# A change to a kernel

A Trainium2 kernel in raw Bass. Each change is traced through the code before it is run; then its result is given, and at the end why.

## The inputs

From the reference program:

~~~python
kernel_name = 'mk_gnn_resnorm_d2_gnn_r8_94ab34'
~~~

The reference program's inputs, by name, type and shape:

~~~text
x: float32 [6250, 128]
src: int32 [100000]
dst: int32 [100000]
edge_type_32: int32 [100000]
edge_weight1: float32 [100000, 1]
L0_gnn_weight: float32 [8, 128, 128]
L0_gnn_w_comp: float32 [32, 8]
L0_gnn_loop_weight: float32 [128, 128]
L0_gnn_h_bias: float32 [128]
L1_gnn_theta_w: float32 [128, 128]
L1_gnn_phi_w: float32 [128, 128]
L1_gnn_fc1_w: float32 [128, 128]
L1_gnn_bn0_g: float32 [128]
L1_gnn_bn0_b: float32 [128]
L1_gnn_bn1_g: float32 [128]
L1_gnn_bn1_b: float32 [128]
~~~

## The kernel

This version passes the check below. Parts that the changes do not touch are left out, as marked.

~~~python
from contextlib import ExitStack
import concourse.bass as bass
from concourse import mybir
P = 128
F32 = mybir.dt.float32
BF16 = mybir.dt.bfloat16
I32 = mybir.dt.int32
ALU = mybir.AluOpType
ACT = mybir.ActivationFunctionType
AX = mybir.AxisListType
EPS = 1e-5
D = 128
TILE = 128
TPC = 4
CHUNK = TILE * TPC
CPG = 4
TPG = TPC * CPG
TPP = TPG // 2
GROUP = CHUNK * CPG
TNODES = 128
TNODES_BITS = 7
WIN = 80
TWIN = 24
WPB = 4
TPR = 8
ROW = TPR * TILE
SPAN = 1 << 13
def take(eng, sem, n=1):
    eng.wait_ge(sem, n)
    eng.sem_inc(sem, -n)
def flat(ap):
    return ap.rearrange("p a b -> p (a b)")
# ... lines 33 to 37 left out
def gnn_kernel(nc, x, src, dst, etype, norm, weight, w_comp, loop_w, h_bias,
               theta, phi, fc1, g0, b0, g1, b1, out):
    N = x.shape[0]
    E = src.shape[0]
    R, B = w_comp.shape
    NW = (N + TNODES - 1) // TNODES
    NXW = (N + WIN - 1) // WIN
    NTW = (N + TWIN - 1) // TWIN
    LASTN = N - (NW - 1) * TNODES
    NBU = (NW + WPB - 1) // WPB
    NWP = NBU * WPB
    NG = (E + GROUP - 1) // GROUP
    NCH = NG * CPG
    NT = NG * TPG
    NR = NT // TPR
    FULLR = E // ROW
    LEDGE = E % ROW
    WHOLE = FULLR // 32 * 32
    NC = (NR + TPC - 1) // TPC
    LASTC = E - (NCH - 1) * CHUNK
    ZW = B * TWIN
    EVEN, ODD = NG - NG // 2, NG // 2
    assert NG % 2 == 1 and NBU % 2 == 1 and NW % 2 == 1
    assert 0 < LASTC <= CHUNK and NR * TPR == NT and FULLR == NR - 1 == WHOLE + 1 and LEDGE and NW > (NBU - 1) * WPB
    assert TPC * TPR == 2 * TPG and NC == NG // 2 + 1 and NR == (NC - 1) * TPC + 2
    assert TPC * R == P and NW == NG
    ctx = ExitStack()
    def sb(name, shape, dt=F32):
        return ctx.enter_context(nc.sbuf_tensor(name, shape, dt))
    def sem(name):
        return ctx.enter_context(nc.semaphore(name))
    with ctx:
        atab = nc.dram_tensor("atab", [NWP * TNODES, 3 * D], BF16, kind="Internal").ap()
        btab = nc.dram_tensor("btab", [NWP * TNODES, D], F32, kind="Internal").ap()
        digits_d = nc.dram_tensor("digits_d", [2, NT * TILE], BF16, kind="Internal").ap()
        bounds_d = nc.dram_tensor("bounds_d", [NR, TPR // TPC], I32, kind="Internal").ap()
        firsts_d = nc.dram_tensor("firsts_d", [NR, TPR], I32, kind="Internal").ap()
        reaches_d = nc.dram_tensor("reaches_d", [NR, TPR], I32, kind="Internal").ap()
        wide_d = nc.dram_tensor("wide_d", [NR, 1], I32, kind="Internal").ap()
        spill = nc.dram_tensor("spill", [NG, P, GROUP], F32, kind="Internal").ap()
        X = sb("X", [P, NWP, D])
        ACC = sb("ACC", [P, NWP * TNODES])
        iota_w = sb("iota_w", [P, TNODES])
# ... lines 81 to 84 left out
        ident = sb("ident", [P, P])
# ... lines 86 to 102 left out
        G = sb("G", [P, 2, TPG, D])
# ... lines 104 to 106 left out
        oh_lo = sb("oh_lo", [P, 2, TPC, TNODES], BF16)
        oh_hi = sb("oh_hi", [P, 2, TPC, NW], BF16)
        small = sb("small", [P, 64])
        theta_s = sb("theta_s", [P, D])
# ... lines 111 to 116 stand in the diff
        diag = sb("diag", [P, D])
        diag_t = sb("diag_t", [P, D])
        loop_s = sb("loop_s", [P, D])
        bn_in = sb("bn_in", [P, 5])
        stats = sb("stats", [P, NCH, 6])
        ln_st = sb("ln_st", [P, NWP, 6])
        ln_mv = sb("ln_mv", [P, NWP, 2])
        ln_r = sb("ln_r", [P, NWP])
        rcnt = sb("rcnt", [P, NWP])
        xn = sb("xn", [P, 2, WPB * D])
        xT = sb("xT", [P, 2, WPB * D])
        bst = sb("bst", [P, 2, WPB * D])
        resid = sb("resid", [P, WPB * D])
# ... lines 130 to 137 left out
        R2 = part(CPG * CHUNK).rearrange("p (s q d) -> p s q d", s=CPG, q=TPC)
        oh3 = part(GROUP)
        digits = oh3[0:2, :].bitcast(BF16).rearrange("p (s n) -> p s n", s=2)
        oh3 = oh3[:, 0:CPG * TPC * WIN].rearrange("p (s q n) -> p s q n", s=CPG, q=TPC)
        ast = part(WPB * 3 * D).bitcast(BF16).rearrange("p (s w a d) -> p s w a d", s=2, w=WPB, a=3)
# ... lines 143 to 148 stand in the diff
        soh = part(2 * TPP * ZW).rearrange("p (s t k n) -> p s t k n", s=2, t=TPP, k=B)
        zs = part(2 * TPP * ZW).rearrange("p (s t k n) -> p s t k n", s=2, t=TPP, k=B)
# ... lines 151 to 154 left out
        rel_oh = part(ROW // 2).bitcast(BF16)
        wbd = part(TPC * B)
        wbd_r = part(TPC * B)
# ... lines 158 to 163 stand in the diff
        r_src, r_dst = (rows(xf, k, I32) for k in range(2))
        r_nrm, f_src, f_rel0, f_rel = (rows(xf, k) for k in range(2, 6))
# ... lines 166 to 168 left out
        dig_hi, dig_lo = (bst[0:NR, k, :].bitcast(BF16).rearrange("p (b e) -> p b e", b=TPR) for k in range(2))
# ... lines 170 to 175 left out
        c_min, c_max, c_base = (part(CPR)[0:NR, :] for _ in range(3))
        c_ext = part(2 * CPR)[0:NR, :].bitcast(I32)
# ... lines 178 to 187 stand in the diff
        wts_in = sem("wts_in")
        dve_self = sem("dve_self")
        act_self = sem("act_self")
# ... lines 191 to 197 left out
        typ_in = sem("typ_in")
        typ_free = sem("typ_free")
        rel_oh_ready = sem("rel_oh_ready")
        coef_ps = sem("coef_ps")
        rows_used = sem("rows_used")
# ... lines 203 to 207 left out
        wide_ready = sem("wide_ready")
        rows_T = sem("rows_T")
# ... lines 210 to 216 stand in the diff
        loop_done = sem("loop_done")
        x_gathered = [sem(f"x_gathered{i}") for i in range(2 * CPG)]
        soh_ready = sem("soh_ready")
        soh_free = sem("soh_free")
# ... lines 221 to 227 stand in the diff
        gathered = [sem(f"gathered{i}") for i in range(2 * CPG)]
        g_free = sem("g_free")
# ... lines 230 to 235 left out
        added = sem("added")
# ... lines 237 to 239 left out
        accw_ready = sem("accw_ready")
        accw_ps = sem("accw_ps")
        sums_turned = sem("sums_turned")
# ... lines 243 to 262 stand in the diff
        aw_free = sem("aw_free")
        awx_in = sem("awx_in")
# ... lines 265 to 293 left out
        def reached(eng, name, s, value):
            eng.wait_ge(s, value)
            eng.sem_inc(ticks[name], 1)
        def by_pairs(eng, n, body):
            body(0, 0, 0)
            body(1, 1, 0)
            with eng.Fori(1, n // 2) as i:
# ... lines 301 to 306 stand in the diff
            return isinstance(i, int) and i == n - 1
        def after(g, h, use, k):
            if k + 1 < CPG:
                return g, h, use, k + 1
            if last(g, NG):
# ... lines 312 to 337 left out
        def win(t, w):
            return t[:, bass.ds(w, 1), :].rearrange("p o d -> p (o d)")
        block = ctx.enter_context(nc.Block())
        @block.sync
        def _(sp):
            sp.wait_ge(pads_set, 3)
            norm_v = norm.rearrange("e o -> (e o)")
            for name, vec, r in (("src", src, r_src), ("dst", dst, r_dst), ("norm", norm_v, r_nrm)):
                to = r.rearrange("p b e -> p (b e)")
                for p0, n, m in ((0, WHOLE, ROW), (WHOLE, 1, ROW), (FULLR, 1, LEDGE)):
                    sp.dma_start(to[p0:p0 + n, 0:m],
                                 vec[p0 * ROW:p0 * ROW + n * m].rearrange("(p e) -> p e", p=n)).then_inc(edges_in[name], 16)
            def load_types(c, row_lengths):
                for q, m in enumerate(row_lengths):
                    row = etype[bass.ds((c * TPC + q) * ROW, m)].rearrange("(o e) -> o e", o=1).to_broadcast([R, m])
                    sp.dma_start(typ_i[q * R:(q + 1) * R, 0:m], row).then_inc(typ_in, 16)
# ... lines 354 to 357 left out
            sp.dma_start(basis, weight.rearrange("b d f -> d b f")).then_inc(wts_in, 16)
            for a, t in ((loop_s, loop_w), (theta_s, theta), (phi_s, phi), (fc1_s, fc1)):
                sp.dma_start(a[:, :], t).then_inc(wts_in, 16)
            for k, v in enumerate((g0, b0, g1, b1, h_bias)):
                sp.dma_start(bn_in[:, k:k + 1], v.rearrange("(f o) -> f o", o=1)).then_inc(wts_in, 16)
# ... lines 363 to 370 left out
                sp.dma_start(to[:, :], of.rearrange("(o b) c -> o (b c)", o=1)).then_inc(bnd_in, 16)
            sp.wait_ge(setup_out, 3)
# ... lines 373 to 400 stand in the diff
            def load_windows(g, h, use):
                for k in range(CPG):
                    if k == CPG // 2 and not last(g, NG):
# ... lines 404 to 407 left out
                    sp.dma_start(aw[0:WIN, k, :, :].rearrange("p a d -> p (a d)"), atab[bass.ds(base, WIN), :]).then_inc(aw_in[k], 16)
                    def further(i):
                        take(sp, awx_free)
                        at_w = nc.s_assert_within(base + i * WIN, 0, N - 1, skip_runtime_bounds_check_because="no window starts past the greatest dst")
                        sp.dma_start(awx[0:WIN].rearrange("p a d -> p (a d)"), atab[bass.ds(at_w, WIN), :]).then_inc(awx_in, 16)
# ... lines 413 to 417 left out
            def load_e(g, h, use):
                take(sp, st_free)
                sp.dma_start(stage[:, h, :], spill[bass.ds(g, 1), :, :].rearrange("o p n -> (o p) n")).then_inc(st_in[h], 16)
# ... lines 421 to 424 left out
            def store_out(u, s, use):
                take(sp, res_ready)
                r = xn[:, s, :].rearrange("p (w d) -> p w d", w=WPB)
                if last(u, NBU):
                    full = NW - 1 - WPB * u
                    if full:
                        sp.dma_start(out[u * WPB * TNODES:(NW - 1) * TNODES, :].rearrange("(w p) d -> p w d", p=P),
                                     r[:, 0:full, :]).then_inc(res_out[s], 16)
                    sp.dma_start(out[(NW - 1) * TNODES:N, :], r[0:LASTN, full, :]).then_inc(res_out[s], 16)
                    sp.wait_ge(res_out[s], 16 * (use + 1 + (full > 0)))
# ... lines 435 to 438 left out
            sp.wait_ge(res_out[1], 16 * (NBU // 2))
        @block.gpsimd
        def _(pool):
            nc.gpsimd.memset(ones[:, :], 1.0).then_inc(const_done, 1)
            nc.gpsimd.memset(onesb[:, :], 1.0).then_inc(const_done, 1)
            nc.gpsimd.memset(ident[:, :], 0.0).then_inc(const_done, 1)
# ... lines 445 to 465 left out
            def gathers(rows_of):
                def one(g, h, use):
                    take(pool, ix_ready)
                    for k in range(CPG):
                        take(pool, g_free)
                        for q in range(TPC):
                            t = TPC * k + q
                            nc.gpsimd.indirect_dma_start(
                                out=G[:, h, t, :], out_offset=None, in_=rows_of,
# ... lines 475 to 485 stand in the diff
            def one_hots(g, h, use):
                nc.gpsimd.tensor_copy(dst_g[:, h, :], dstT[:, bass.ds(TPG * g, TPG)]).then_inc(pool_self, 1)
                take(pool, pool_self)
                for k in range(CPG):
                    take(pool, oh_free)
                    for q in range(TPC):
                        t = TPC * k + q
                        ins = nc.gpsimd.tensor_scalar(oh3[:, k, q, :], iota_w[:, 0:WIN], dst_g[:, h, t:t + 1], None, ALU.is_equal)
                    ins.then_inc(oh_ready, 1)
            by_pairs(pool, NG, one_hots)
        @block.tensor
        def _(pe):
            pe.wait_ge(const_done, 9)
            arrays = iter(range(6))
            def to_columns(f):
# ... lines 501 to 503 left out
                for b in range(TPR):
                    mm = pe.transpose(PS[:, 2 + 2 * (k % 3) + b // 4, (b % 4) * NR:(b % 4 + 1) * NR], f[:, b, :], ident[0:NR, 0:NR])
                mm.then_inc(rows_T, 1)
# ... lines 507 to 515 left out
            pe.wait_ge(wts_in, 16 * 10)
            pe.wait_ge(cols_ready, 6)
            for k, a in enumerate((theta_s, phi_s, fc1_s)):
                mm = pe.transpose(PS[:, 6, k * D:(k + 1) * D], a[:, :], ident[:, :])
            mm.then_inc(wT_ps, 1)
            pe.wait_ge(coef_consts, 1)
            def look_up_coef():
                take(pe, rel_oh_ready)
                for b in range(TPR):
                    for a in range(3):
                        mm = pe.matmul(PS[:, 4, 2 * P + b * TPC * B:2 * P + (b + 1) * TPC * B], rel_oh[:, b * TILE:(b + 1) * TILE],
                                       wbd_p[:, a, :], start=(a == 0), stop=(a == 2), skip_group_check=True)
# ... lines 528 to 533 stand in the diff
                for c in range(2):
                    k = 2 * p + c
                    reached(pe, "pe", x_gathered[CPG * h + k], 16 * TPC * (use + 1))
                    take(pe, z_copied)
                    for q in range(TPC):
                        mm = pe.matmul(PS[:, 2 * c + q // 2, (q % 2) * ZW:(q % 2 + 1) * ZW], G[:, h, TPC * k + q, :],
                                       soh[:, p, TPC * c + q, :, :].rearrange("p k n -> p (k n)"), start=True, stop=True)
                    mm.then_inc(z_ready, 1)
            def basis_product(p, coef_too):
# ... lines 543 to 545 left out
                for b in range(B):
                    mm = pe.matmul(PS[:, 4 + p, 0:TPP * TWIN], basis[:, b, :], zs[:, p, :, b, :],
                                   start=(b == 0), stop=(b == B - 1), skip_group_check=True)
                mm.then_inc(seg_ready, 1)
            def add_messages(wide_tiles):
                def one(g, h, use):
# ... lines 552 to 555 left out
                    def tile(j, reach):
                        def further(i):
# ... lines 558 to 560 left out
                            for b in range(B):
                                mm = pe.matmul(PS[:, 6, ZW:ZW + TWIN], basis[:, b, :], zsx[:, b, :], start=(b == 0), stop=(b == B - 1))
                            mm.then_inc(segx_ready, 1)
                        further_windows(pe, reach, further)
                    if wide_tiles:
                        tile_windows(pe, g, tile, whole_group)
# ... lines 567 to 579 stand in the diff
            by_width(pe, add_messages)
            def turn_sums(u, s, use):
                take(pe, accw_ready)
                take(pe, accw_used)
# ... lines 584 to 603 stand in the diff
                take(pe, d_free)
                pe.matmul(PS[:, k % 2, :], onesb[0:2, :], digits[:, h, k * CHUNK:(k + 1) * CHUNK],
                          start=True, stop=True).then_inc(d_ready, 1)
            def edge_features(g, h, use):
                for k in range(CPG):
# ... lines 609 to 619 left out
                    for a in range(3):
                        mm = pe.matmul(PS[:, 2 + k % 2, :], aw[0:WIN, k, a, :], ohT[0:WIN, k % 2, :],
                                       start=False, stop=(a == 2), skip_group_check=True)
                    mm.then_inc(look_done, 1)
                    take(pe, cnt_oh)
                    for q in range(TPC):
                        mm = pe.matmul(PS[:, 7, 0:NW], oh_lo[:, k % 2, q, :], oh_hi[:, k % 2, q, :],
                                       start=(isinstance(g, int) and g == 0 and k == 0 and q == 0),
                                       stop=(last(g, NG) and k == CPG - 1 and q == TPC - 1), skip_group_check=True)
                    mm.then_inc(cnt_done, 1)
                    def further(i):
# ... lines 631 to 635 left out
                        mm.then_inc(lookx_done, 1)
# ... lines 637 to 651 left out
            def second_again(g, h, use, k):
# ... lines 653 to 661 left out
                mm.then_inc(y_ready, 1)
            def sum_edges(g, h, use):
                for k in range(CPG):
# ... lines 665 to 672 left out
                    for q in range(TPC):
                        mm = pe.matmul(PS[:, 4 + k % 2, 0:WIN], R2[:, k, q, :], oh3[:, k, q, :],
                                       start=(q == 0), stop=(q == TPC - 1))
                    mm.then_inc(seg_ready, 1)
                    def further(i):
                        take(pe, ohx_ready)
                        for q in range(TPC):
                            mm = pe.matmul(PS[:, 6, 0:WIN], R2[:, k, q, :], ohx[:, q, :],
                                           start=(q == 0), stop=(q == TPC - 1))
                        mm.then_inc(segx_ready, 1)
# ... lines 683 to 689 left out
        def _(act):
            act.wait_ge(const_done, 9)
            act.wait_ge(edges_in["src"], 48)
            act.activation(f_src, r_src, ACT.Copy).then_inc(src_rows, 1)
            def columns(k, to):
                act.wait_ge(rows_T, k + 1)
                at_b = 2 + 2 * (k % 3)
                act.activation(to[:, 0:NT].rearrange("p (r a b) -> p a b r", a=2, b=TPR // 2), PS[:, at_b:at_b + 2, 0:TPR // 2 * NR].rearrange("p a (b r) -> p a b r", r=NR), ACT.Copy).then_inc(cols_ready, 1)
            columns(0, srcT)
            for k, to in enumerate((dst0T, normT, dstT, hiT, loT)):
# ... lines 700 to 709 stand in the diff
                    act.sem_inc(g_free, 1)
                    if c == 1:
                        act.sem_inc(soh_free, 1)
                    act.activation(zs[:, p, TPC * c:TPC * (c + 1), :, :].rearrange("p (a q) k n -> p a (q k n)", a=2),
# ... lines 714 to 746 stand in the diff
            act.sem_inc(e_free, 2)
            def store_e(g, h, use):
                if not first_use(use):
                    reached(act, "act", stored[h], 16 * use)
                    take(act, e_measured)
                for k in range(CPG):
                    take(act, e_ready)
                    act.activation(stage[:, h, k * CHUNK:(k + 1) * CHUNK], PS[:, 2 + k % 2, :],
                                   ACT.Copy).then_inc(act_self, 1)
# ... lines 756 to 758 left out
                act.dma_start(spill[bass.ds(g, 1), :, :].rearrange("o p n -> (o p) n"), stage[:, h, :]).then_inc(stored[h], 16)
                if not isinstance(g, int) or g + 2 < NG:
                    take(act, ix_free)
                    act.activation(ix[:, h, :], srcT[:, bass.ds((g + 2) * TPG, TPG)], ACT.Copy).then_inc(ix_ready, 1)
# ... lines 763 to 772 left out
            def deviation(at):
                take(act, bn_var)
                act.activation(small[:, at + 3:at + 4], small[:, at + 2:at + 3], ACT.Sqrt).then_inc(bn_sd, 1)
            deviation(0)
            act.wait_ge(bn0_ready, 1)
            def relu_e(g, h, use):
                reached(act, "act", st_in[h], 16 * (use + 1))
                take(act, hot_free)
                act.activation(hot[:, h, :], stage[:, h, :], ACT.Relu, bias=small[:, 6:7],
                               scale=small[:, 5:6]).then_inc(hot_ready, 1)
# ... lines 783 to 785 left out
            def relu_e_again(g, h, use, k):
# ... lines 787 to 789 left out
                act.activation(hot[:, h, c], stage[:, h, c], ACT.Relu, bias=small[:, 6:7],
                               scale=small[:, 5:6]).then_inc(hot_ready, 1)
            def relu_e2(g, h, use):
                for k in range(CPG):
                    if not last(g, NG):
# ... lines 795 to 797 left out
                    act.activation(R2[:, k, :, :].rearrange("p q d -> p (q d)"), PS[:, k, :],
                                   ACT.Relu).then_inc(r2_ready, 1)
# ... lines 800 to 806 stand in the diff
        def _(dve):
            def step(ins):
                ins.then_inc(dve_self, 1)
                take(dve, dve_self)
            for r, fill in ((r_src, 0), (r_dst, -1), (r_nrm, 0.0)):
# ... lines 812 to 817 stand in the diff
            dve.wait_ge(edges_in["dst"], 48)
            step(dve.tensor_copy(f_dst, r_dst))
            step(dve.tensor_scalar(f_min, f_dst, 0.0, float(1 << 13), ALU.is_lt, ALU.mult))
            step(dve.tensor_tensor(f_min, f_min, f_dst, ALU.add))
            step(dve.tensor_reduce(t_min, f_min, AX.X, ALU.min))
            step(dve.tensor_reduce(t_max, f_dst, AX.X, ALU.max))
# ... lines 824 to 877 left out
            dve.sem_inc(rows_used, 1)
            dve.sem_inc(wT_done, 1)
            step(dve.tensor_copy(steps0, iota_w[:, 0:TWIN]))
            def one_hot_types():
                take(dve, typ_in, 16 * TPC)
                step(dve.tensor_scalar(rel_oh, typ_i, rel_col[:, :], None, ALU.is_equal))
                dve.sem_inc(typ_free, 1)
# ... lines 885 to 898 left out
            def add_sums(g, k, bank):
# ... lines 900 to 905 left out
                dve.tensor_tensor(acc, acc, PS[:, bank + k % 2, 0:WIN], ALU.add).then_inc(added, 1)
                def further(i):
# ... lines 908 to 915 left out
                    dve.tensor_tensor(accx, accx, PS[:, bank + 2, 0:WIN], ALU.add).then_inc(added, 1)
                further_windows(dve, reach, further)
            coefs = coef.rearrange("p t k -> p (t k)")
            def scaled_hot(g, p, j):
# ... lines 920 to 923 left out
                if j == TPP - 1:
                    ins.then_inc(soh_ready, 1)
            def add_tile(at, p, t):
                acc = ACC[:, bass.ds(at, TWIN)]
                take(dve, added)
                dve.tensor_tensor(acc, acc, PS[:, 4 + p, t * TWIN:(t + 1) * TWIN], ALU.add).then_inc(added, 1)
            def add_messages(wide_tiles):
                def tile(g, h):
                    def one(j, reach):
                        t = TPG * g + j
                        def further(i):
# ... lines 935 to 946 left out
                            dve.sem_inc(added, 1)
                        further_windows(dve, reach, further)
                    return one
                def half(g, h, use, p):
# ... lines 951 to 967 left out
                    if not first:
                        take(dve, added)
                        dve.sem_inc(added, 1)
                        dve.sem_inc(seg_free, 1)
                def one(g, h, use):
                    if wide_tiles:
                        tile_windows(dve, g, tile(g, h), lambda: take(dve, group_in))
                    half(g, h, use, 0)
                    half(g, h, use, 1)
# ... lines 977 to 983 stand in the diff
                by_pairs(dve, NG, one)
                starts = firsts_of(dve, TPG * NG - TPP, TPP)
# ... lines 986 to 988 left out
            for p in range(2):
# ... lines 990 to 995 stand in the diff
            dve.sem_inc(added, 1)
# ... lines 997 to 1003 stand in the diff
            def layer_norm_stats():
                dve.drain()
                m0, m1, v0, v1 = ln_st[:, :, 1], ln_st[:, :, 4], ln_st[:, :, 2], ln_st[:, :, 5]
                step(dve.tensor_tensor(ln_mv[:, :, 0], m0, m1, ALU.add))
                step(dve.tensor_scalar(ln_mv[:, :, 0], ln_mv[:, :, 0], 0.5, None, ALU.mult))
                step(dve.tensor_tensor(ln_mv[:, :, 1], m0, m1, ALU.subtract))
                step(dve.tensor_scalar(ln_mv[:, :, 1], ln_mv[:, :, 1], 0.5, None, ALU.mult))
                step(dve.tensor_tensor(ln_mv[:, :, 1], ln_mv[:, :, 1], ln_mv[:, :, 1], ALU.mult))
                step(dve.tensor_tensor(ln_r[:, :], v0, v1, ALU.add))
                step(dve.scalar_tensor_tensor(out=ln_mv[:, :, 1], in0=ln_r[:, :], scalar=1.0 / D, in1=ln_mv[:, :, 1],
                                              op0=ALU.mult, op1=ALU.add))
                step(dve.tensor_scalar(ln_mv[:, :, 1], ln_mv[:, :, 1], EPS, None, ALU.add))
                dve.sem_inc(var_ready, 1)
                take(dve, sd_ready)
                step(dve.reciprocal(ln_r[:, :], ln_r[:, :]))
            def normalise(u, s):
                for w in range(WPB):
                    v = u * WPB + w
                    ins = dve.tensor_scalar(xn[:, s, w * D:(w + 1) * D], win(X, v), ln_mv[:, bass.ds(v, 1), 0],
# ... lines 1023 to 1062 stand in the diff
                tiles = bass.ds(TPG * g + TPC * k, TPC)
                take(dve, cnt_done)
                dve.tensor_tensor(oh_lo[:, k % 2, :, :], over(steps_lo, TPC, TNODES), each(loT[:, tiles], TNODES), ALU.is_equal)
                dve.tensor_tensor(oh_hi[:, k % 2, :, :], over(steps_hi, TPC, NW), each(hiT[:, tiles], NW),
# ... lines 1067 to 1075 left out
            def first_moments(g, h, k):
                c = CPG * g + k
                take(dve, e_copied)
                cols = LASTC if last(c, NCH) else CHUNK
# ... lines 1080 to 1124 left out
            def second_moments(g, h, use):
                for k in range(CPG):
# ... lines 1127 to 1129 left out
                    dve.bn_stats(win(stats, c), PS[:, CPG * h + k, 0:cols]).then_inc(e2_free, 1)
# ... lines 1131 to 1159 left out
            dve.sem_inc(added, 1)
# ... lines 1161 to 1197 left out
~~~

## The check

Each version is built for the chip and then run in the instruction-level simulator with its race detector on. The run must end, and the outputs must be finite and agree with the reference within bounds. A version can fail by a data race, a semaphore race, a deadlock, NaN or inf, wrong values, a read of memory that it has not written, or a refusal by the build. The simulator fills memory that was never written with NaN and refuses most reads of bytes that still belong to an earlier tile.

## Change 1, to the kernel above

~~~diff
--- before.py
+++ after.py
@@ -111,6 +111,9 @@
         phi_s = sb("phi_s", [P, D])
         fc1_s = sb("fc1_s", [P, D])
         thph = sb("thph", [P, 2 * D])
+        center = sb("center", [P, D])
+        ctab = sb("ctab", [P, 3 * D])
+        ssq = sb("ssq", [P, NWP])
         fc1T = sb("fc1T", [P, D])
         fc1sT = sb("fc1sT", [P, D])
         shift3 = sb("shift3", [96, TPC, D], BF16)
@@ -143,6 +146,7 @@
         aw = part(CPG * 3 * D // 2).bitcast(BF16).rearrange("p (s a d) -> p s a d", s=CPG, a=3)
         dst_g = part(2 * TPG).rearrange("p (s t) -> p s t", s=2)
         awx = part(3 * D // 2).bitcast(BF16).rearrange("p (a d) -> p a d", a=3)
+        square = R2[:, 0:2, :, :]
         hot = G[:, :, :, :].rearrange("p s t d -> p s (t d)")
         at[0] = 0
         coef = part(NC * TPC * TPR * B).rearrange("p (t k) -> p t k", k=B)
@@ -158,6 +162,7 @@
         wbd_p = part(3 * TPC * B // 2).bitcast(BF16).rearrange("p (a n) -> p a n", a=3)
         p_int = part(2).bitcast(I32)
         xf, accf = flat(X[:, :, :]), ACC[:, :]
+        XT = xf
         def rows(of, k, dt=F32):
             v = of[0:NR, ROW * k:ROW * (k + 1)]
             return (v if dt is F32 else v.bitcast(dt)).rearrange("p (b e) -> p b e", b=TPR)
@@ -178,10 +183,11 @@
         c_win = part(CPR)[0:NR, :].bitcast(I32)
         PS = ctx.enter_context(nc.psum_tensor("PS", [P, 8, 512], F32))
         steps0 = PS[:, 6, 2 * P:2 * P + TWIN]
-        steps_lo, steps_hi = PS[:, 5, 0:TNODES], PS[:, 5, TNODES:TNODES + NW]
+        steps_lo, steps_hi = PS[:, 6, 0:TNODES], PS[:, 6, TNODES:TNODES + NW]
         const_done = sem("const_done")
         pads_set = sem("pads_set")
-        x_in = sem("x_in")
+        x_in = [sem("x_in0"), sem("x_in1")]
+        xw_free = sem("xw_free")
         edges_in = {v: sem(f"{v}_rows_in") for v in ("src", "dst", "norm")}
         wcomp_in = sem("wcomp_in")
         wbd_zero = sem("wbd_zero")
@@ -210,7 +216,6 @@
         cols_ready = sem("cols_ready")
         wT_ps = sem("wT_ps")
         wT_done = sem("wT_done")
-        xwin_ready = sem("xwin_ready")
         xwT_ps = sem("xwT_ps")
         xwT_ready = sem("xwT_ready")
         loop_ps = sem("loop_ps")
@@ -221,7 +226,6 @@
         z_ready = sem("z_ready")
         z_copied = sem("z_copied")
         zx_ready = sem("zx_ready")
-        sums_done = sem("sums_done")
         zx_copied = sem("zx_copied")
         ix_ready = sem("ix_ready")
         ix_free = sem("ix_free")
@@ -243,20 +247,20 @@
         accw_used = sem("accw_used")
         var_ready = sem("var_ready")
         sd_ready = sem("sd_ready")
-        xn_ready = sem("xn_ready")
-        xn_kept = sem("xn_kept")
-        xn_free = sem("xn_free")
-        nT_ps = sem("nT_ps")
-        nT_ready = sem("nT_ready")
+        cw_ps = sem("cw_ps")
+        xres_ready = sem("xres_ready")
+        cb_ps = sem("cb_ps")
+        cb_free = sem("cb_free")
+        squares_ready = sem("squares_ready")
+        r_ready = sem("r_ready")
         a_ps = sem("a_ps")
-        b_ps = sem("b_ps")
-        b_copied = sem("b_copied")
-        a_split = sem("a_split")
+        a_free = sem("a_free")
+        as_ready = sem("as_ready")
+        as_free = sem("as_free")
         ast_ready = sem("ast_ready")
         bst_ready = sem("bst_ready")
         ast_out = [sem("ast_out0"), sem("ast_out1")]
         bst_out = [sem("bst_out0"), sem("bst_out1")]
-        tabs_done = sem("tabs_done")
         dig_in = [sem("dig_in0"), sem("dig_in1")]
         dig_free = sem("dig_free")
         aw_in = [sem(f"aw_in{k}") for k in range(CPG)]
@@ -301,6 +305,8 @@
                 body(2 * i, 0, i)
                 body(2 * i + 1, 1, i)
             body(n - 1, 0, n // 2)
+        def windows_of(u):
+            return range(NW - WPB * u + 1 if last(u, NBU) else WPB)
         def first_use(use):
             return isinstance(use, int) and use == 0
         def last(i, n):
@@ -373,28 +379,41 @@
             for k, dg in enumerate((dig_hi, dig_lo)):
                 sp.dma_start(digits_d[k, :].rearrange("(p b e) -> p b e", p=NR, e=TILE), dg).then_inc(rows_out, 16)
             sp.wait_ge(rows_out, 16 * 6)
-            sp.wait_ge(rows_used, 1)
-            sp.dma_start(X[:, 0:NW - 1, :], x[0:(NW - 1) * TNODES, :].rearrange("(w p) d -> p w d", p=P)).then_inc(x_in, 16)
-            sp.dma_start(X[0:LASTN, NW - 1, :], x[(NW - 1) * TNODES:N, :]).then_inc(x_in, 16)
-            with sp.Fori(1, NC - 1) as c:
-                take(sp, typ_free)
-                load_types(c, [ROW] * TPC)
-            take(sp, typ_free)
-            load_types(NC - 1, [ROW, LEDGE])
-            sp.sem_inc(typ_in, 2 * 16)
-            def store_tables(u, s, use):
-                rows_u = bass.ds(u * (WPB * TNODES), WPB * TNODES)
-                take(sp, bst_ready)
-                sp.dma_start(btab[rows_u, :].rearrange("(w p) d -> p w d", p=P),
-                             bst[:, s, :].rearrange("p (w d) -> p w d", w=WPB)).then_inc(bst_out[s], 16)
+            def first_pass(g, h, use):
+                take(sp, xw_free)
+                if last(g, NG):
+                    sp.dma_start(xn[0:LASTN, h, 0:D], x[(NW - 1) * TNODES:N, :]).then_inc(x_in[h], 16)
+                else:
+                    sp.dma_start(xn[:, h, 0:D], x[bass.ds(g * TNODES, TNODES), :]).then_inc(x_in[h], 16)
+                    if h == 0:
+                        take(sp, typ_free)
+                        if last(use + 1, NC):
+                            load_types(NC - 1, [ROW, LEDGE])
+                            sp.sem_inc(typ_in, 2 * 16)
+                        else:
+                            load_types(use + 1, [ROW] * TPC)
+            sp.sem_inc(xw_free, 2)
+            first_pass(0, 0, 0)
+            first_pass(1, 1, 0)
+            with sp.Fori(1, NG // 2 - 1) as i:
+                first_pass(2 * i, 0, i)
+                first_pass(2 * i + 1, 1, i)
+            for g in range(NG - 3, NG):
+                first_pass(g, g % 2, g // 2)
+            def store_b(u, s, use):
+                n = len(windows_of(u))
+                take(sp, bst_ready, 2)
+                sp.dma_start(btab[bass.ds(u * (WPB * TNODES), n * TNODES), :].rearrange("(w p) d -> p w d", p=P),
+                             bst[:, s, 0:n * D].rearrange("p (w d) -> p w d", w=n)).then_inc(bst_out[s], 16)
+            by_pairs(sp, NBU, store_b)
+            def store_a(u, s, use):
+                n = len(windows_of(u))
                 take(sp, ast_ready)
-                sp.dma_start(atab[rows_u, :].rearrange("(w p) n -> p w n", p=P),
-                             ast[:, s, :, :, :].rearrange("p w a d -> p w (a d)")).then_inc(ast_out[s], 16)
-            by_pairs(sp, NBU, store_tables)
-            for o in (ast_out, bst_out):
-                sp.wait_ge(o[0], 16 * (NBU - NBU // 2))
-                sp.wait_ge(o[1], 16 * (NBU // 2))
-            sp.sem_inc(tabs_done, 1)
+                sp.dma_start(atab[bass.ds(u * (WPB * TNODES), n * TNODES), :].rearrange("(w p) n -> p w n", p=P),
+                             ast[:, s, 0:n, :, :].rearrange("p w a d -> p w (a d)")).then_inc(ast_out[s], 16)
+            by_pairs(sp, NBU, store_a)
+            sp.wait_ge(ast_out[0], 16 * (NBU - NBU // 2))
+            sp.wait_ge(ast_out[1], 16 * (NBU // 2))
             def load_digits(g, h):
                 take(sp, dig_free)
                 sp.dma_start(digits[:, h, :], digits_d[:, bass.ds(g * GROUP, GROUP)]).then_inc(dig_in[h], 16)
@@ -475,11 +494,8 @@
                                 in_offset=bass.IndirectOffsetOnAxis(ap=ix[:, h, t:t + 1], axis=0),
                             ).then_inc(gathered[CPG * h + k], 16)
                 by_pairs(pool, NG, one)
-            def keep(u, s, use):
-                take(pool, xn_kept)
-                nc.gpsimd.tensor_copy(flat(X[:, bass.ds(u * WPB, WPB), :]), xn[:, s, :]).then_inc(xn_free, 1)
-            by_pairs(pool, NBU, keep)
-            pool.wait_ge(tabs_done, 1)
+            pool.wait_ge(bst_out[0], 16 * (NBU - NBU // 2))
+            pool.wait_ge(bst_out[1], 16 * (NBU // 2))
             gathers(btab[:, :])
             nc.gpsimd.memset(ACC[:, :], 0.0).then_inc(acc_zero, 1)
             pool.wait_ge(pass3_go, 1)
@@ -528,6 +544,7 @@
                 return mm
             pe.wait_ge(wT_done, 1)
             look_up_coef().then_inc(coef_ps, 1)
+            pe.matmul(PS[:, 5, 0:2 * D], center[:, :], thph[:, :], start=True, stop=True).then_inc(cw_ps, 1)
             pe.wait_ge(wide_ready, 1)
             def scaled_sums(h, use, p):
                 take(pe, soh_ready)
@@ -567,13 +584,13 @@
                     scaled_sums(h, use, 0)
                     if not (isinstance(g, int) and g == 0):
                         basis_product(1, False)
-                    take(pe, xwin_ready)
+                    reached(pe, "pe", x_in[h], 16 * (use + 1))
                     take(pe, loop_done)
                     pe.transpose(PS[:, 7, 0:P], xn[:, h, 0:D], ident[:, :]).then_inc(xwT_ps, 1)
                     scaled_sums(h, use, 1)
                     basis_product(0, h == 0 and not last(g, NG))
                     take(pe, xwT_ready)
-                    pe.matmul(PS[:, 7, P:2 * P], loop_s[:, :], xT[:, h, 0:D], start=True, stop=True).then_inc(loop_ps, 1)
+                    pe.matmul(PS[:, 7, P:2 * P], loop_s[:, :], XT[:, bass.ds(g * TNODES, TNODES)], start=True, stop=True).then_inc(loop_ps, 1)
                 by_pairs(pe, NG, one)
                 take(pe, z_copied, 2)
                 basis_product(1, False)
@@ -584,20 +601,25 @@
                 for w in range(WPB):
                     mm = pe.transpose(PS[:, s, w * D:(w + 1) * D], xT[:, s, w * D:(w + 1) * D], ident[:, :])
                 mm.then_inc(sums_turned, 1)
-            by_pairs(pe, NBU, turn_sums)
-            def node_tables(u, s, use):
-                take(pe, xn_ready)
-                for w in range(WPB):
-                    mm = pe.transpose(PS[:, 2 + s, w * D:(w + 1) * D], xn[:, s, w * D:(w + 1) * D], ident[:, :])
-                mm.then_inc(nT_ps, 1)
-                take(pe, nT_ready)
-                for half, bank, free, full in ((0, 4 + s, a_split, a_ps), (1, 6 + s, b_copied, b_ps)):
-                    take(pe, free)
-                    for w in range(WPB):
-                        mm = pe.matmul(PS[:, bank, w * D:(w + 1) * D], xT[:, s, w * D:(w + 1) * D],
-                                       thph[:, half * D:(half + 1) * D], start=(w == 0), stop=(w == WPB - 1), skip_group_check=True)
-                    mm.then_inc(full, 1)
-            by_pairs(pe, NBU, node_tables)
+            def centred(u, s, use):
+                take(pe, xres_ready)
+                take(pe, cb_free, 2)
+                for w in windows_of(u):
+                    mm = pe.matmul(PS[:, 2 * s + w // 2, w % 2 * 2 * D:(w % 2 + 1) * 2 * D], ACC[:, bass.ds((u * WPB + w) * TNODES, TNODES)],
+                                   ctab[:, 0:2 * D], start=True, stop=True, skip_group_check=True)
+                mm.then_inc(cb_ps, 1)
+            for u in range(NBU):
+                centred(u, u % 2, u // 2)
+            def dst_tables(u, s, use):
+                take(pe, a_free)
+                for w in windows_of(u):
+                    mm = pe.matmul(PS[:, 4 + s, w * D:(w + 1) * D], ACC[:, bass.ds((u * WPB + w) * TNODES, TNODES)],
+                                   ctab[:, 2 * D:3 * D], start=True, stop=True, skip_group_check=True)
+                mm.then_inc(a_ps, 1)
+            for u in range(NBU):
+                dst_tables(u, u % 2, u // 2)
+            take(pe, cb_free, 4)
+            take(pe, a_free, 2)
             def spread_dst(g, h, use, k):
                 if k == 0:
                     reached(pe, "pe", dig_in[h], 16 * (use + 1))
@@ -700,10 +722,8 @@
                 columns(k + 1, to)
             act.wait_ge(rows_used, 1)
             act.activation(ACC[:, :], ones[:, 0:1].to_broadcast([P, NWP * TNODES]), ACT.Copy, scale=0.0).then_inc(acc_zero, 1)
-            act.wait_ge(x_in, 32)
             act.sem_inc(z_copied, 2)
             def copy_z(g, h, use):
-                act.activation(xn[:, h, 0:D], win(X, g), ACT.Copy).then_inc(xwin_ready, 1)
                 for k in range(CPG):
                     p, c = k // 2, k % 2
                     take(act, z_ready)
@@ -714,33 +734,46 @@
                                    PS[:, 2 * c:2 * c + 2, 0:2 * ZW], ACT.Copy).then_inc(z_copied, 1)
                     if k == 2:
                         take(act, xwT_ps)
-                        act.activation(xT[:, h, 0:D], PS[:, 7, 0:P], ACT.Copy).then_inc(xwT_ready, 1)
+                        act.sem_inc(xw_free, 1)
+                        act.activation(XT[:, bass.ds(g * TNODES, TNODES)], PS[:, 7, 0:P], ACT.Copy).then_inc(xwT_ready, 1)
             by_pairs(act, NG, copy_z)
-            def turned_sums(bias):
-                def copy_sums(u, s, use):
-                    if not first_use(use):
-                        take(act, accw_ps)
-                    act.activation(xT[:, s, :], ACC[:, bass.ds(u * (WPB * TNODES), WPB * TNODES)], ACT.Identity,
-                                   bias=bias).then_inc(accw_ready, 1)
-                by_pairs(act, NBU, copy_sums)
-                take(act, accw_ps, 2)
-            act.wait_ge(wts_in, 16 * 10)
-            take(act, sums_done)
-            turned_sums(bn_in[:, 4:5])
-            take(act, var_ready)
-            act.activation(ln_r[:, :], ln_mv[:, :, 1], ACT.Sqrt).then_inc(sd_ready, 1)
-            def copy_b(u, s, use):
-                take(act, nT_ps)
-                act.activation(xT[:, s, :], PS[:, 2 + s, :], ACT.Copy).then_inc(nT_ready, 1)
-                take(act, b_ps)
+            def squares(u, s):
+                take(act, cb_ps)
+                for w in windows_of(u):
+                    v = u * WPB + w
+                    ins = act.activation(square[:, s, w, :], PS[:, 2 * s + w // 2, w % 2 * 2 * D:w % 2 * 2 * D + D], ACT.Square,
+                                         accum_out=ssq[:, bass.ds(v, 1)])
+                ins.then_inc(squares_ready, 1)
+            def src_tables(u, s, use):
+                if not last(u, NBU):
+                    squares(u + 1, 1 - s)
+                n = len(windows_of(u))
+                at_u = bass.ds(u * WPB, n)
+                take(act, var_ready)
+                act.activation(ln_mv[:, at_u, 1], ln_mv[:, at_u, 0], ACT.Sqrt).then_inc(sd_ready, 1)
+                take(act, r_ready)
                 if not first_use(use):
                     reached(act, "act", bst_out[s], 16 * use)
-                act.activation(bst[:, s, :], PS[:, 6 + s, :], ACT.Copy).then_inc(act_self, 1)
+                for w in range(n // 2):
+                    ins = act.activation(bst[:, s, w * D:(w + 1) * D], PS[:, 2 * s + w // 2, (w % 2 * 2 + 1) * D:(w % 2 * 2 + 2) * D],
+                                         ACT.Copy, scale=ln_r[:, bass.ds(u * WPB + w, 1)])
+                ins.then_inc(act_self, 1)
                 take(act, act_self)
+                act.sem_inc(cb_free, 1)
                 act.sem_inc(bst_ready, 1)
-                act.sem_inc(b_copied, 1)
-            act.sem_inc(b_copied, 2)
-            by_pairs(act, NBU, copy_b)
+            squares(0, 0)
+            by_pairs(act, NBU, src_tables)
+            def scaled_a(u, s, use):
+                take(act, a_ps)
+                take(act, as_free)
+                for w in windows_of(u):
+                    ins = act.activation(xT[:, s, w * D:(w + 1) * D], PS[:, 4 + s, w * D:(w + 1) * D], ACT.Copy,
+                                         scale=ln_r[:, bass.ds(u * WPB + w, 1)])
+                ins.then_inc(act_self, 1)
+                take(act, act_self)
+                act.sem_inc(a_free, 1)
+                act.sem_inc(as_ready, 1)
+            by_pairs(act, NBU, scaled_a)
             for h in range(2):
                 take(act, ix_free)
                 act.activation(ix[:, h, :], srcT[:, h * TPG:(h + 1) * TPG], ACT.Copy).then_inc(ix_ready, 1)
@@ -800,7 +833,12 @@
             for k in range(CPG):
                 relu_e_again(0, 0, 0, k)
             by_pairs(act, NG, relu_e2)
-            turned_sums(0.0)
+            def copy_sums(u, s, use):
+                if not first_use(use):
+                    take(act, accw_ps)
+                act.activation(xT[:, s, :], ACC[:, bass.ds(u * (WPB * TNODES), WPB * TNODES)], ACT.Copy).then_inc(accw_ready, 1)
+            by_pairs(act, NBU, copy_sums)
+            take(act, accw_ps, 2)
             take(act, var_ready)
             act.activation(ln_r[:, :], ln_mv[:, :, 1], ACT.Sqrt).then_inc(sd_ready, 1)
         @block.vector
@@ -812,6 +850,7 @@
                 dve.memset(r.rearrange("p b e -> p (b e)")[WHOLE:NR, LEDGE:ROW], fill).then_inc(pads_set, 1)
             dve.wait_ge(const_done, 9)
             step(dve.tensor_copy(p_int[:, 0:1], node_col[:, 0:1]))
+            step(dve.tensor_scalar(center[:, :], ident[:, :], 1.0 / D, None, ALU.subtract))
             step(dve.tensor_scalar(p_int[:, 1:2], p_int[:, 0:1], R.bit_length() - 1, None, ALU.arith_shift_right))
             step(dve.scalar_tensor_tensor(out=rel_col[:, :], in0=p_int[:, 1:2], scalar=-float(R), in1=p_int[:, 0:1],
                                           op0=ALU.mult, op1=ALU.add))
@@ -977,7 +1016,8 @@
                     acc = ACC[:, bass.ds(g * TNODES, TNODES)]
                     take(dve, loop_ps)
                     take(dve, added)
-                    dve.tensor_tensor(acc, acc, PS[:, 7, P:2 * P], ALU.add).then_inc(added, 1)
+                    dve.scalar_tensor_tensor(out=acc, in0=PS[:, 7, P:2 * P], scalar=bn_in[:, 4:5], in1=acc,
+                                             op0=ALU.add, op1=ALU.add).then_inc(added, 1)
                     take(dve, added)
                     dve.sem_inc(added, 1)
                     dve.sem_inc(loop_done, 1)
@@ -990,6 +1030,10 @@
                 for j in range(TPP):
                     scaled_hot(0, p, j)
                 step(dve.drain())
+            take(dve, cw_ps)
+            dve.tensor_copy(ctab[:, 0:D], center[:, :])
+            dve.tensor_copy(ctab[:, D:2 * D], PS[:, 5, D:2 * D])
+            step(dve.tensor_copy(ctab[:, 2 * D:3 * D], PS[:, 5, 0:D]))
             dve.sem_inc(seg_free, 2)
             dve.sem_inc(loop_done, 1)
             take(dve, acc_zero)
@@ -997,7 +1041,6 @@
             by_width(dve, add_messages)
             take(dve, added)
             take(dve, seg_free)
-            dve.sem_inc(sums_done, 1)
             def moments(u):
                 for w in range(WPB):
                     dve.bn_stats(win(ln_st, u * WPB + w), win(X, u * WPB + w))
@@ -1023,40 +1066,60 @@
                                             ln_r[:, bass.ds(v, 1)], ALU.subtract, ALU.mult)
                 return ins
             dve.sem_inc(accw_used, 2)
-            def residual0(u, s, use):
-                take(dve, sums_turned)
-                dve.sem_inc(accw_ps, 1)
-                xb = flat(X[:, bass.ds(u * WPB, WPB), :])
-                step(dve.scalar_tensor_tensor(out=xb, in0=PS[:, s, :], scalar=0.0, in1=xb, op0=ALU.max, op1=ALU.add))
-                dve.sem_inc(accw_used, 1)
-                moments(u)
-            by_pairs(dve, NBU, residual0)
-            layer_norm_stats()
-            dve.sem_inc(a_split, 2)
-            dve.sem_inc(xn_free, 2)
-            def send_normal(u, s, use):
-                take(dve, xn_free)
-                step(normalise(u, s))
-                dve.sem_inc(xn_kept, 1)
-                dve.sem_inc(xn_ready, 1)
+            dve.sem_inc(cb_free, 4)
+            dve.sem_inc(a_free, 2)
+            dve.sem_inc(as_free, 2)
+            def residual0(u):
+                cols = bass.ds(u * (WPB * TNODES), len(windows_of(u)) * TNODES)
+                dve.scalar_tensor_tensor(out=ACC[:, cols], in0=ACC[:, cols], scalar=0.0, in1=XT[:, cols],
+                                         op0=ALU.max, op1=ALU.add).then_inc(xres_ready, 1)
+            def normalise0(u, s, use):
+                n = len(windows_of(u))
+                at_u = bass.ds(u * WPB, n)
+                take(dve, squares_ready)
+                step(dve.tensor_scalar(ln_mv[:, at_u, 0], ssq[:, at_u], 1.0 / D, EPS, ALU.mult, ALU.add))
+                dve.sem_inc(var_ready, 1)
+                if not last(u, NBU) and not last(u, NBU - 1):
+                    residual0(u + 2)
+                take(dve, sd_ready)
+                step(dve.reciprocal(ln_r[:, at_u], ln_mv[:, at_u, 1]))
+                dve.sem_inc(r_ready, 1)
+                if not first_use(use):
+                    reached(dve, "dve", bst_out[s], 16 * use)
+                for w in range(n):
+                    v = u * WPB + w
+                    bank, at_w = 2 * s + w // 2, w % 2 * 2 * D
+                    r = ln_r[:, bass.ds(v, 1)]
+                    if w >= n // 2:
+                        ins = dve.tensor_scalar(bst[:, s, w * D:(w + 1) * D], PS[:, bank, at_w + D:at_w + 2 * D], r, None, ALU.mult)
+                    ins0 = dve.tensor_scalar(win(X, v), PS[:, bank, at_w:at_w + D], r, None, ALU.mult)
+                step(ins0)
+                dve.sem_inc(cb_free, 1)
+                dve.sem_inc(bst_ready, 1)
+            residual0(0)
+            residual0(1)
+            normalise0(0, 0, 0)
+            normalise0(1, 1, 0)
+            with dve.Fori(1, NBU // 2 - 1) as i:
+                normalise0(2 * i, 0, i)
+                normalise0(2 * i + 1, 1, i)
+            for u in range(NBU - 3, NBU):
+                normalise0(u, u % 2, u // 2)
             def split_a(u, s, use):
-                if not last(u, NBU):
-                    send_normal(u + 1, 1 - s, use + s)
-                take(dve, a_ps)
+                n = len(windows_of(u))
+                take(dve, as_ready)
                 if not first_use(use):
                     reached(dve, "dve", ast_out[s], 16 * use)
-                ps = PS[:, 4 + s, :].rearrange("p (w d) -> p w d", w=WPB)
-                res = resid[:, :].rearrange("p (w d) -> p w d", w=WPB)
-                hi, mid, low = (ast[:, s, :, a, :] for a in range(3))
-                step(dve.tensor_copy(hi, ps))
-                step(dve.tensor_tensor(res, ps, hi, ALU.subtract))
-                dve.sem_inc(a_split, 1)
+                a_s = xT[:, s, 0:n * D].rearrange("p (w d) -> p w d", w=n)
+                res = resid[:, 0:n * D].rearrange("p (w d) -> p w d", w=n)
+                hi, mid, low = (ast[:, s, 0:n, a, :] for a in range(3))
+                step(dve.tensor_copy(hi, a_s))
+                step(dve.tensor_tensor(res, a_s, hi, ALU.subtract))
+                dve.sem_inc(as_free, 1)
                 step(dve.tensor_copy(mid, res))
                 step(dve.tensor_tensor(low, res, mid, ALU.subtract))
                 dve.sem_inc(ast_ready, 1)
-            send_normal(0, 0, 0)
             by_pairs(dve, NBU, split_a)
-            take(dve, xn_free, 2)
             step(dve.tensor_copy(steps_lo, iota_w[:, :]))
             step(dve.tensor_copy(steps_hi, iota_h[:, :]))
             def count_hots(g, k):
~~~

### Trace

1. Hunks in order.
- SBUF gains `center`, `ctab`, `ssq`. `square` is a view of R2, and `XT` is a view of X.
- `steps_lo`/`steps_hi` move from bank 5 to bank 6.
- Semaphores: `x_in` becomes a pair. `xw_free`, `cw_ps`, `xres_ready`, `cb_*`, `squares_ready`, `r_ready`, `as_*` and `a_free` are new. `xwin_ready`, `sums_done`, `xn_*`, `nT_*`, `b_*`, `a_split` and `tabs_done` go.
- `windows_of` is new.
- SP: x is loaded window by window into xn, with type loads interleaved. `store_b` and `store_a` are separate.
- Pool: `keep` goes, and the wait is on `bst_out`.
- PE: product into bank 5, `XT` operand, `centred` (banks 0-3), `dst_tables` (banks 4-5).
- ACT: XT copy, squares, half of bst, `scaled_a`.
- DVE: `center`, `ctab`, bias folded into the loop add, `residual0`, `normalise0`, new `split_a`.

2. Sizes. The asserts give NR = WHOLE + 2 = 2·NG with WHOLE a multiple of 32, so NR could be 34, 66 or 98. Taking NR=98: NG=NW=49, NBU=13, NWP=52, NC=25. With NW odd, the last block holds 1 or 3 real windows, so `windows_of(last)` is 2 or 4, always even. For 49 it is windows 48 and 49.

3. SP first pass. Calls are g=0,1; the Fori i=1..22 gives 2..45; then 46,47,48. Type chunks `use + 1` run 1..23, and chunk 24 at g=46, where `last(24, 25)` holds and the two missing increments are added. That is the old set. `xw_free` starts at 2, and the load of g+2 needs ACT's increment after `take(act, xwT_ps)`, so xn[h] has been read. Only one load per `x_in[h]` is in flight, and PE waits 16·(use+1).

4. Can the interleaved `typ_free` block x? At g=0 it needs the setup one-hot. At g=2 it needs chunk 1's one-hot, requested with the g=0 product (`h == 0 and not last`). Chunk 1 is issued before x of g=1, so no cycle appears in printed lines. The exact DVE position of that one-hot is left out.

5. SP dropped `wait_ge(rows_used, 1)`. The X rows are still protected: ACT waits rows_used before its first XT write, and SP waited `rows_out` 96 before the x load that leads to that write. Whether a setup row lives in xn is in omitted lines.

6. Last window: only LASTN partitions of xn[0] are loaded. The others hold window 46, finite, and become columns of nodes past N. XT window 49 is not written by `copy_z`, yet `residual0(12)` reads it. The former code also read those X pad bytes in `residual0`, and they reached atab, where zero times NaN would spread. Their fill is in omitted lines; `rows` ends at column 6·1024 = window 48, so it does not overlap window 49.

7. PE product into bank 5. `center` is written before `thph`, and `wT_done` covers both. ACT's column reads of banks 4-5 ended at cols_ready 6. DVE copies bank 5 after `take(dve, cw_ps)` and before `sem_inc(seg_free, 2)`. The `basis_product` wait on seg_free is left out, but seg_free is granted only afterwards. `center` is I − 1/D and symmetric, so the product is C·thph, with phi − theta in D:2D and theta in 0:D, as copied.

8. Bias. `(PS + bias) + acc` runs once per window g=0..48, then max with 0 plus x: same as before. bn_in is visible to DVE because PE waited `wts_in` 160 before the `wT_ps` transposes that feed `thph`.

9. DVE indices. Residuals 0 and 1 go first. normalise0(0) and (1) issue 2 and 3; the Fori i=1..4 covers u=2..9 and issues 4..11; static u=10 issues 12; u=11 and 12 issue none. X aliases XT, so does win(X, v) overwrite unread XT? Block u was consumed by residual0(u), whose completion led through xres_ready, cb_ps and squares_ready to this write. Closed.

10. ACT indices. At u=11 inside the Fori, `squares(u + 1)` is symbolic, so four windows are squared for block 12. Windows 50 and 51 read bank 1, left by centred(10), finite, and write ssq columns 50-51 (size 52). DVE's reads of that bank preceded cb_free, and PE's next write there follows `take(pe, cb_free, 4)`. Harmless.

11. Can `cb_free` ≥ 2 be met by ACT twice? ACT's u=1 increment needs r_ready(1), which DVE gives after its own u=0 increment. DVE's u=1 increment needs sd_ready(1), after ACT's u=0 increment. So pairs complete in order. bst_ready has the same structure. Totals: 4+26−26 = 4 and a_free 2+13−13 = 2, both taken at the end.

12. Cycle test. PE centred(u+1) needs residual u+1, issued in normalise0(u−1), and the freeing of block u−1. ACT squares u+1 before serving var_ready(u), and DVE has already issued that residual by then. Nothing waits backwards.

13. PSUM banks. PE rewrites banks 2s and 2s+1 only after both readers increment. After r_ready, ACT reads phi columns of windows 0,1 in bank 2s while DVE reads `PS[:, bank, at_w:at_w + D]` of windows 0,1 in that same bank. Nothing orders these two reads. The bytes are disjoint and both accesses are reads, so there is no data hazard. Yet the Trainium skill's PSUM page states that ScalarE and VectorE reads of one bank and quadrant collide on silicon, disjoint columns included. Whether the simulator's detector counts read against read is not shown. This remains open.

14. Table coverage. btab and atab now get rows up to 50·128 = 6400. A window starts at most at N−1, and N ≤ 49·128, so it ends at most at 6271+80 = 6351. Inside.

15. Pool zeroes ACC after `gathers`. Does PE still read ACC in dst_tables? The gathers take ix_ready, which ACT issues after every `take(act, a_ps)`. Closed. btab's readers wait for 16·7 and 16·6.

16. `square` over R2 covers old coef bytes. Their readers finished before centred, whose cb_ps gates the write. xT is handed over through as_ready/as_free, ast through ast_out. Bank 6 for the step tables: printed PE writes in the edge pass go to banks 0-3 and 7; the rest is left out. X windows 50-51 keep the fill of step 6 and feed only padding statistics.

17. Weighing. Handshakes, trip counts and ranges close. The riskiest new access is the shared read of bank 2s in step 13: the printed lines leave it unordered, but with no writer it changes no value, and writers are held off by `take(pe, cb_free, 2)`. If the detector counts reads against reads, it is the first failure, as a bank conflict. Without that, the forecast is a pass.

Verdict before the run: it passes the check (chance of passing: 62 in 100).

### Result

The version failed with a data race.

~~~text
PsumBankConflict: PSUM bank conflict (core 0): Activation READ(PS) and the earlier DVE READ(PS) both use PSUM bank 0, partitions 0-31, and nothing orders them: the earlier instruction is DVE instruction #1730 and engine Activation is only synchronized with DVE instructions through #1729.
Prior Instruction I-12734 : DVE TensorScalarPtr out=[dt.float32@X_set:[[6656, 128], [1, 128]]] in=[dt.float32@PS_set:[[4096, 128], [1, 128]], dt.float32@ln_r_set:[[52, 128], [1, 1]]] op0=AluOpType.mult reverse0=False op1=AluOpType.bypass reverse1=False apply_transpose=False is_tensor_scalar_addr=False is_scalar_tensor_tensor=False is_tensor_tensor_scan=False negate_second_output=False 
Current Instruction I-8400 : ACT Activation out=[dt.float32@bst_set:[[1024, 128], [1, 128]]] in=[dt.float32@PS_set+128:[[4096, 128], [1, 128]], 0, dt.float32@ln_r_set:[[52, 128], [1, 1]], 0] func=ActivationFunctionType.Copy 
~~~

## Trying a fix

Step 13 found it: after `r_ready` ACT's phi read at PS+128 (bank 0, I-8400) and DVE's centred read I-12734, instruction #1730, lack an order. DVE must read bank 2s after ACT; block 12 (n=2) too. A new semaphore before w=1, windows taken downwards, covers both block sizes.

~~~diff
--- before.py
+++ after.py
@@ -254,4 +254,5 @@
         squares_ready = sem("squares_ready")
         r_ready = sem("r_ready")
+        phi_read = sem("phi_read")
         a_ps = sem("a_ps")
         a_free = sem("a_free")
@@ -762,4 +763,5 @@
                 act.sem_inc(cb_free, 1)
                 act.sem_inc(bst_ready, 1)
+                act.sem_inc(phi_read, 1)
             squares(0, 0)
             by_pairs(act, NBU, src_tables)
@@ -1087,5 +1089,7 @@
                 if not first_use(use):
                     reached(dve, "dve", bst_out[s], 16 * use)
-                for w in range(n):
+                for w in reversed(range(n)):
+                    if w == 1:
+                        take(dve, phi_read)
                     v = u * WPB + w
                     bank, at_w = 2 * s + w // 2, w % 2 * 2 * D
~~~

DVE reads bank 2s+1 while ACT reads bank 2s, then waits for ACT's completed copies. Thirteen increments meet thirteen takes, each ordered before the next through `r_ready`. ACT needs nothing from DVE after `r_ready` of the same block, so no cycle forms. One semaphore is added and no memory. The remaining risk is a later fault that the first hid: the bank 6 step tables, the padding of block 12, or left-out lines. Chance of passing: 77 in 100.

The patched version passed the check.

The run confirms that ordering the reads of bank 2s satisfies the check; it was not run on a chip. The patch cures the fault and keeps the shared `bst` work, giving up the overlap on bank 2s, so the last block's DVE reads all wait. "DVE must read bank 2s after ACT" is too strong: the reverse order or separate banks would do. The check reports no other fault in the patched version. The hunks were not tested singly.

## Why change 1 failed

The deciding rule comes from the Trainium skill's PSUM page: two engines on one bank and quadrant collide, reads included. It reports `PSUM_COLLISION` and wrong data for overlapping readers, so a chip would be harmed when the reads overlap. Before the change separate banks protected these lines: ACT read banks 2+s and 6+s, and DVE's `split_a` read 4+s.

The trace in hindsight. Step 13 quoted `PS[:, bank, at_w:at_w + D]` but left the pair open by asking whether the detector counts read against read. "There is no data hazard" is false there, and so is step 17's "with no writer it changes no value": the page that step 13 itself names says that colliding readers mostly get wrong data. The order of `r_ready` before both engines' reads was printed too. Step 17 ranked this access as the riskiest; those facts were enough to forecast the failure instead of a pass.

`ln_r_set` with 52 columns confirms NWP=52, hence 13 blocks. Steps 3, 9 and 11 count `first_pass`, `normalise0` and `cb_free` (4+26−26) correctly. Step 14's 6400 rows is twelve blocks of 512 rows plus two windows of 128. Step 11's pairing of `cb_free` also stands in the patched version, which keeps one increment from each engine.

To carry over. When a change lets two engines access PSUM in the same stretch, list each engine's banks and quadrants between the shared release semaphore and the next wait. Unordered accesses by two engines to one bank and quadrant are a conflict, even when both are reads and the columns are disjoint.
